# A change to a kernel

A Trainium2 kernel in raw Bass. Each change is traced through the code before it is run; then its result is given, and at the end why.

## The inputs

The reference program's inputs, by name, type and shape:

~~~text
L0_attn_x: float32 [1, 2048, 128]
L0_attn_Wq: float32 [128, 1024]
L0_attn_Wk: float32 [128, 1024]
L0_attn_Wv: float32 [128, 1024]
L0_attn_Wo: float32 [1024, 128]
L0_attn_W_feat: float32 [64, 128]
L0_ffn_Wr1: float32 [128, 32]
L0_ffn_br1: float32 [32]
L0_ffn_Wr2: float32 [32, 8]
L0_ffn_br2: float32 [8]
L0_ffn_Ws1: float32 [128, 512]
L0_ffn_bs1: float32 [512]
L0_ffn_Ws2: float32 [512, 128]
L0_ffn_bs2: float32 [128]
L0_ffn_We1: float32 [8, 128, 512]
L0_ffn_be1: float32 [8, 512]
L0_ffn_We2: float32 [8, 512, 128]
L0_ffn_be2: float32 [8, 128]
~~~

## The kernel

This version passes the check below. Parts that the changes do not touch are left out, as marked.

~~~python
from contextlib import ExitStack
import concourse.bass as bass
import concourse.mybir as mybir
F32 = mybir.dt.float32
F32R = mybir.dt.float32r
U32 = mybir.dt.uint32
I32 = mybir.dt.int32
ALU = mybir.AluOpType
ACT = mybir.ActivationFunctionType
AX = mybir.AxisListType
P = 128
HD = 64
NF = 128
HG = 4
NCHUNK = 16
UNIT = 4
TU = UNIT * P
EV = HD + 1
LN_EPS = 1e-5
EPS = 1e-6
def build(nc, x, Wq, Wk, Wv, Wo, W_feat, Wr1, br1, Wr2, br2, Ws1, bs1, Ws2, bs2, We1, be1, We2, be2, out):
    T, C = x.shape[1], x.shape[2]
    H = Wq.shape[1] // HD
    NG = H // HG
    GW = HG * HD
    NU = NCHUNK // UNIT
    R = Wr1.shape[1]
    E, _, I = We1.shape
    IB = I // P
    TOP = 2
    TILES = TOP * NCHUNK + E - 1
    SHIFT = P.bit_length() - 1
    RING = 3
# ... lines 34 to 36 left out
    x_slots = nc.dram_tensor("x_slots", (TILES * P, C), F32, kind="Internal").ap()
    y_slots = nc.dram_tensor("y_slots", (TILES * P, C), F32, kind="Internal").ap()
    with ExitStack() as ctx:
        def sb(name, shape, dt=F32):
            return ctx.enter_context(nc.sbuf_tensor(name, shape, dt))
        def sem(name):
            return ctx.enter_context(nc.semaphore(name))
# ... lines 44 to 49 left out
        mean_var = sb("mean_var", [P, NCHUNK, 2])
        rstd = sb("rstd", [P, NCHUNK])
        minus_half = sb("minus_half", [P, NCHUNK])
        minus_mean = sb("minus_mean", [P, NCHUNK])
        w_raw = sb("w_raw", [P, 3, GW])
        w_hi = sb("w_hi", [P, 3, GW], F32R)
# ... lines 56 to 66 left out
        places, used = {}, 0
        for name, size in (("probs", HG * P), ("k_tok", HG * NF), ("state", 2 * HG * EV), ("y", HG * HD), ("yT", 2 * P)):
            places[name] = slice(used, used + size)
            used += size
        small = sb("small", [P, used])
# ... lines 72 to 97 left out
        before = sb("before", [P, P])
# ... lines 99 to 116 left out
        EARLY = E + 1 - 4 * TU // I
        stack_hi = e1_hi[:, EARLY:, :].rearrange("p e i -> p (e i)").rearrange("p (s h t) -> p s h t", s=2, h=2)
        stack_lo = e1_lo[:, EARLY:, :].rearrange("p e i -> p (e i)").rearrange("p (s h t) -> p s h t", s=2, h=2)
        s1_rows = sb("s1_rows", [P, P])
        s1_b = sb("s1_b", [P, IB])
        e1_b = sb("e1_b", [P, E, I])
        squares = e1_b[:, 0:2, :]
        e2 = sb("e2", [P, E + 1, IB, C])
        acc = xn
        x_ring = sb("x_ring", [P, RING, C])
        y_ring = sb("y_ring", [P, RING, C])
        got = e1_raw[:, :, :].rearrange("p a (b k c) -> p (a b) k c", b=2, k=TOP)
        bank = [ctx.enter_context(nc.psum_tensor(f"bank{i}", [P, 512], F32)) for i in range(8)]
        PROJ, VY, FEAT, SCORE, KTOK, OUT, STATE = bank[0], bank[1], bank[2:4], bank[4], bank[5], bank[6], bank[7]
        x_in = [sem(f"x_in{i}") for i in range(NU)]
        w_in = [sem("wq_in"), sem("wk_in"), sem("wv_in")]
        wo_in, wf_in = sem("wo_in"), sem("wf_in")
        r_in, b_in, e2_in, bd_in, e1b_in = sem("r_in"), sem("b_in"), sem("e2_in"), sem("bd_in"), sem("e1b_in")
        e1_in = [sem("e1_in0"), sem("e1_in1")]
        out_done = sem("out_done")
        consts_done = sem("consts_done")
        bd_zero = sem("bd_zero")
        half_done = sem("half_done")
        var_done, eps_done, pow_done, rstd_done = sem("var_done"), sem("eps_done"), sem("pow_done"), sem("rstd_done")
        r_split = sem("r_split")
        w_hi_done = [sem("wq_hi_done"), sem("wk_hi_done"), sem("wv_hi_done")]
        w_split = [sem("wq_split"), sem("wk_split"), sem("wv_split")]
        hi_done = sem("hi_done")
        e1_split, late_split = sem("e1_split"), sem("late_split")
        xn_done, xn_half_done = sem("xn_done"), sem("xn_half_done")
        xt_ready, xhi_done, xlo_done = sem("xt_ready"), sem("xhi_done"), sem("xlo_done")
        dve = sem("dve")
        rh_ready, rh_done, lg_ready = sem("rh_ready"), sem("rh_done"), sem("lg_ready")
        lg_done, ex_done, d_done, e2x_done = sem("lg_done"), sem("ex_done"), sem("d_done"), sem("e2x_done")
        w_done, wt_ready, wt_done = sem("w_done"), sem("wt_ready"), sem("wt_done")
        wf_high, wf_split = sem("wf_high"), sem("wf_split")
        proj_ready = sem("proj_ready")
        q_high, q_low, squared, sq_high = sem("q_high"), sem("q_low"), sem("squared"), sem("sq_high")
        sq_low = [sem("sq0_low"), sem("sq1_low")]
        feat_ready, phi_done = sem("feat_ready"), sem("phi_done")
        score_ready, masked = sem("score_ready"), sem("masked")
        ktok_ready, ktok_done = sem("ktok_ready"), sem("ktok_done")
        outp_ready, y_done = sem("outp_ready"), sem("y_done")
        vy_ready, v_done, yt_ready, yt_done = sem("vy_ready"), sem("v_done"), sem("yt_ready"), sem("yt_done")
        den_done, lgs_done = sem("den_done"), sem("lgs_done")
        st_ready, st_done, s_added = sem("st_ready"), sem("st_done"), sem("s_added")
        chosen_done, rank_ready, rank_done, slots_done = sem("chosen_done"), sem("rank_ready"), sem("rank_done"), sem("slots_done")
        experts_done, zeroed = sem("experts_done"), sem("zeroed")
        scattered = [sem(f"scattered{u}") for u in range(NU)]
        tile_in = [sem(f"tile_in{i}") for i in range(RING)]
        h_ready, h_done = sem("h_ready"), sem("h_done")
        o_ready, o_done = sem("o_ready"), sem("o_done")
        t_ready, t_hi, t_lo = sem("t_ready"), sem("t_hi"), sem("t_lo")
        l1_ready, l1_biased, l1_done = sem("l1_ready"), sem("l1_biased"), sem("l1_done")
        ht_ready, ht_done = sem("ht_ready"), sem("ht_done")
        l2_ready, l2_done = sem("l2_ready"), sem("l2_done")
# ... lines 173 to 177 left out
        FEAT_AHEAD, PROJ_AHEAD = 4, 5
        KEPT = NCHUNK + FEAT_AHEAD
        def group_0(step, after, between):
            for i in range(-PROJ_AHEAD, NCHUNK):
                step(0, i, (0, KEPT))
                between(i)
            after(0)
        def slot_kept(step):
            step(1, -1, (KEPT, NG * NCHUNK))
        def other_groups(eng, step, after, between, first_chunk):
            slots = (KEPT, NG * NCHUNK)
            first_chunk()
            with eng.Fori(1, NG - 1) as g:
                for i in range(NCHUNK):
                    step(g, i, slots)
                after(g)
            for i in range(NCHUNK):
                step(NG - 1, i, slots)
                between(i)
            after(NG - 1)
        def proj_bank(i):
            return SCORE if i < 0 and (i + PROJ_AHEAD) % 2 else PROJ
        def ahead(g, i, by, slots):
            return not isinstance(g, int) or slots[0] <= g * NCHUNK + i + by < slots[1]
        HEADS = ((slice(0, HD), 0), (slice(HD, P), 1))
        def nothing(i):
            pass
        L1_AHEAD, X_AHEAD, LOAD_AHEAD = 2, RING, 2 * RING
        assert TILES > 2 * LOAD_AHEAD
        def over_tiles(eng, turn, shared_end, attention_start):
            for s in range(-LOAD_AHEAD, RING):
                turn(s, s % RING, s // RING)
                if s == -L1_AHEAD:
                    shared_end()
            with eng.Fori(1, (TILES - LOAD_AHEAD) // RING) as r:
                for k in range(RING):
                    turn(r * RING + k, k, r)
            for s in range(TILES - LOAD_AHEAD, TILES):
                turn(s, s % RING, s // RING)
                if s == TILES - 1 - L1_AHEAD:
                    attention_start()
        def within(s, by):
            return not isinstance(s, int) or 0 <= s + by < TILES
        RESPLIT = {9: (0, 14), 11: (1, 16), 12: (2, 16)}
        GATHERS = {i: (i // 3 * 4 + 2, i // 3 * 4 + 3) if i % 3 == 2 else (i // 3 * 4 + i % 3,) for i in range(NCHUNK // 4 * 3)}
        GATES = {12: (0,), 13: (1,), 14: (2, 3)}
        POOL_PARTS = tuple((u * UNIT, (u + 1) * UNIT) for u in range(NU - 1))
        DVE_PARTS = ((NCHUNK - UNIT, NCHUNK - 1), (NCHUNK - 1, NCHUNK))
        ROUTER = {-5: (0, 1), -4: (2, 3)}
        LOGITS = {-3: (0, 1), -2: (2,), -1: (3,)}
        RANK_STEP = 5
        WEIGHTS_STEP = NCHUNK - 2
        ZERO_DMAS = -(-TILES // NCHUNK)
        @block.sync
        def _(sp):
            for u in range(NU):
                sp.dma_start(x_sb[:, u * UNIT:(u + 1) * UNIT, :], x_d[:, u * UNIT:(u + 1) * UNIT, :]).then_inc(x_in[u], 16)
            for j, (src, arrived) in enumerate(((Wq, w_in[0]), (Wk, w_in[1]), (Wv, w_in[2]))):
                sp.dma_start(w_raw[:, j, :], src[:, 0:GW]).then_inc(arrived, 16)
            sp.wait_ge(bd_zero, 1)
            sp.dma_start(wr1[:, 0:R], Wr1).then_inc(r_in, 16)
            sp.dma_start(br1_c[:, :], br1.rearrange("(r a) -> r a", a=1)).then_inc(r_in, 16)
            sp.dma_start(wr2[0:R, :], Wr2).then_inc(r_in, 16)
            sp.dma_start(wr2[R:R + 1, :], br2.rearrange("(a e) -> a e", a=1)).then_inc(r_in, 16)
            sp.dma_start(wf_raw[0:HD, 0, :], W_feat).then_inc(wf_in, 16)
            sp.dma_start(wf_raw[HD:P, 1, :], W_feat).then_inc(wf_in, 16)
            sp.dma_start(wo[:, :, :], Wo.rearrange("(b p) c -> p b c", p=P)).then_inc(wo_in, 16)
            for j, src in enumerate((Wq, Wk, Wv)):
                sp.wait_ge(w_split[j], 1)
                sp.dma_start(w_raw[:, j, :], src[:, GW:2 * GW]).then_inc(w_in[j], 16)
            def first_layer(e):
                if e >= EARLY + 2:
                    sp.wait_ge(late_split, e - 1 - EARLY)
                elif e >= 2:
                    sp.wait_ge(e1_split, e - 1)
                sp.dma_start(e1_raw[:, e % 2, :], Ws1 if e == 0 else We1[e - 1]).then_inc(e1_in[e % 2], 16)
            first_layer(0)
            first_layer(1)
# ... lines 256 to 279 left out
            def turn(s, k, r):
                if within(s, LOAD_AHEAD):
                    if not isinstance(s, int) or s >= -X_AHEAD:
                        sp.wait_ge(t_ready, s + (X_AHEAD + 1))
                    sp.dma_start(x_ring[:, k, :], x_by_tile[:, bass.ds(s + LOAD_AHEAD, 1), :]).then_inc(tile_in[k], 16)
                if within(s, 0):
                    sp.wait_ge(l2_done, s + 1)
                    sp.dma_start(y_by_tile[:, bass.ds(s, 1), :], y_ring[:, k, :]).then_inc(stored[k], 16)
            over_tiles(sp, turn, lambda: None, lambda: None)
            with sp.Fori(1, NG - 1) as g:
                for j, src in enumerate((Wq, Wk, Wv)):
                    sp.wait_ge(w_split[j], g + 1)
                    sp.dma_start(w_raw[:, j, :], src[:, bass.ds((g + 1) * GW, GW)]).then_inc(w_in[j], 16)
            for parts, complete in ((POOL_PARTS, pool_res_done), (DVE_PARTS, res_done)):
                for j, (first, upto) in enumerate(parts):
                    sp.wait_ge(complete, j + 1)
                    sp.dma_start(out_d[:, first:upto, :], x_sb[:, first:upto, :]).then_inc(out_done, 16)
            sp.wait_ge(out_done, 16 * (len(POOL_PARTS) + len(DVE_PARTS)))
        @block.gpsimd
        def _(pool):
            nc.gpsimd.memset(ident[:, :], 0.0).then_inc(consts_done, 1)
            pool.wait_ge(consts_done, 1)
            nc.gpsimd.affine_select(out=ident[:, :], in_=ident[:, :], compare_op=ALU.not_equal, fill=1.0, base=0,
                                    pattern=[[-1, P]], channel_multiplier=1).then_inc(consts_done, 1)
            nc.gpsimd.memset(minus_half[:, :], -0.5)
            nc.gpsimd.memset(s1_rows[:, :], 0.0)
            nc.gpsimd.memset(wr1[:, :], 0.0).then_inc(bd_zero, 1)
            nc.gpsimd.memset(ones[:, :], 1.0)
            nc.gpsimd.memset(before[:, :], 1.0)
            nc.gpsimd.iota(iota_t[:, :, :], pattern=[[1, TILES], [0, E - 1]], base=0, channel_multiplier=0,
                           allow_small_or_imprecise_dtypes=True)
            nc.gpsimd.iota(iota_e[:, :, :], pattern=[[0, NCHUNK], [1, E]], base=0, channel_multiplier=0,
                           allow_small_or_imprecise_dtypes=True)
            nc.gpsimd.memset(causal[:, :], 1.0).then_inc(consts_done, 1)
            pool.wait_ge(consts_done, 3)
            nc.gpsimd.affine_select(out=causal[:, :], in_=causal[:, :], compare_op=ALU.is_ge, fill=0.0, base=0,
                                    pattern=[[1, P]], channel_multiplier=-1)
            for u in range(NU):
                part = slice(u * UNIT, (u + 1) * UNIT)
                pool.wait_ge(var_done, u + 1)
                nc.gpsimd.tensor_scalar(rstd[:, part], mean_var[:, part, 1], LN_EPS, None, ALU.add).then_inc(eps_done, 1)
                pool.wait_ge(eps_done, u + 1)
                nc.gpsimd.tensor_tensor(rstd[:, part], rstd[:, part], minus_half[:, part], ALU.pow).then_inc(pow_done, 1)
            nc.gpsimd.affine_select(out=before[:, :], in_=before[:, :], compare_op=ALU.is_gt, fill=0.0, base=0,
                                    pattern=[[1, P]], channel_multiplier=-1).then_inc(consts_done, 1)
            splits = [0]
            def split(hi, lo, raw):
                nc.gpsimd.tensor_copy(hi, raw).then_inc(hi_done, 1)
                splits[0] += 1
                pool.wait_ge(hi_done, splits[0])
                return nc.gpsimd.tensor_tensor(lo, raw, hi.bitcast(F32), ALU.subtract)
            pool.wait_ge(r_in, 64)
            split(wr1_hi, wr1_lo, wr1[:, :]).then_inc(r_split, 1)
            nc.gpsimd.memset(v1[:, :, :, :, HD:EV], 1.0).then_inc(consts_done, 1)
            pool.wait_ge(r_split, 1)
            pool.wait_ge(consts_done, 5)
            def step(g, i, slots):
                if ahead(g, i, PROJ_AHEAD, slots):
                    s = (i + PROJ_AHEAD) % 2
                    slot_end = g * NCHUNK + (i + PROJ_AHEAD + 1)
                    def low(rows, h):
                        return nc.gpsimd.tensor_tensor(stack_lo[rows, s, h, :], squares[rows, s, :],
                                                       stack_hi[rows, s, h, :].bitcast(F32), ALU.subtract)
                    if not isinstance(slot_end, int) or slot_end > 1:
                        pool.wait_ge(sq_low[0], slot_end - 1)
                        pool.wait_ge(sq_low[1], slot_end - 1)
                    pool.wait_ge(sq_high, slot_end * 2 - 1)
                    low(slice(HD, P), 0).then_inc(sq_low[0], 1)
                    if i >= 0:
                        pool.wait_ge(sq_low[0], slot_end)
                        pool.wait_ge(sq_high, slot_end * 2)
                        low(slice(0, HD), 1).then_inc(sq_low[1], 1)
            def scatter(k, n):
                nc.gpsimd.indirect_dma_start(x_slots, bass.IndirectOffsetOnAxis(ap=slot[:, k, n:n + 1], axis=0),
                                             xn[:, n, :], None).then_inc(scattered[n // UNIT], 16)
            SCATTER_STEP = RANK_STEP + 3
            def first_layer(e):
                pool.wait_ge(e1_in[e % 2], 16 * (e // 2 + 1))
                split(e1_hi[:, e, :], e1_lo[:, e, :], e1_raw[:, e % 2, :]).then_inc(e1_split, 1)
            def between(i):
                if -1 <= i < EARLY + 1:
                    pool.wait_ge(sq_low[0], i + PROJ_AHEAD + 1)
                    pool.wait_ge(sq_low[1], i + PROJ_AHEAD + 1)
                if i == -1:
                    nc.gpsimd.memset(s_sum[:, :, :], 0.0).then_inc(consts_done, 1)
                    pool.wait_ge(consts_done, 6)
                if i == 0:
                    nc.gpsimd.memset(be2_bd[:, :, :], 0.0).then_inc(bd_zero, 1)
                    pool.wait_ge(bd_zero, 2)
                if 1 <= i < EARLY + 1:
                    first_layer(i - 1)
                    pool.wait_ge(e1_split, i)
                if i >= SCATTER_STEP:
                    if i == SCATTER_STEP:
                        pool.wait_ge(slots_done, 1)
                        pool.wait_ge(zeroed, 16 * ZERO_DMAS)
                    n = i - SCATTER_STEP
                    for m in range(n, NCHUNK if i == NCHUNK - 1 else n + 1):
                        for k in range(TOP):
                            scatter(k, m)
                    if i + 1 + PROJ_AHEAD < KEPT:
                        pool.wait_ge(scattered[n // UNIT], 16 * TOP * (n % UNIT + 1))
            def after(g):
                pass
            group_0(step, after, between)
            def gather_chunks(i):
                for n in GATHERS.get(i, ()):
                    if n == 0:
                        for k in range(RING):
                            pool.wait_ge(stored[k], 16 * (TILES // RING))
                    if n >= 4:
                        pool.wait_ge(combined, n - 3)
                    for k in range(TOP):
                        nc.gpsimd.indirect_dma_start(got[:, n % 4, k, :], None, y_slots,
                                                     bass.IndirectOffsetOnAxis(ap=slot[:, k, n:n + 1], axis=0)).then_inc(gathered[n % 4], 16)
                for n in GATHERS.get(i, ()):
                    pool.wait_ge(gathered[n % 4], 16 * TOP * (n // 4 + 1))
            slot_kept(step)
            other_groups(pool, step, after, gather_chunks, lambda: None)
            for j, (first, upto) in enumerate(POOL_PARTS):
                part = slice(first, upto)
                pool.wait_ge(g_done, j + 1)
                pool.wait_ge(s_added, (NG - 1) * NCHUNK + upto)
                nc.gpsimd.tensor_tensor(s_sum[:, part, :], s_sum[:, part, :], acc[:, part, :], ALU.mult).then_inc(pool_m_done, 1)
                pool.wait_ge(pool_m_done, j + 1)
                nc.gpsimd.tensor_tensor(x_sb[:, part, :], x_sb[:, part, :], s_sum[:, part, :], ALU.add).then_inc(pool_res_done, 1)
        @block.tensor
        def _(pe):
            def mm3(dst, l_hi, l_lo, r_hi, r_lo, start=True, stop=True):
                nc.tensor.matmul(dst, l_hi, r_hi, start=start, stop=False)
                nc.tensor.matmul(dst, l_hi, r_lo, start=False, stop=False)
                return nc.tensor.matmul(dst, l_lo, r_hi, start=False, stop=stop)
# ... lines 412 to 419 left out
            def step(g, i, slots):
# ... lines 421 to 437 left out
                def feature(h):
                    j = n + FEAT_AHEAD
                    s = (i + FEAT_AHEAD) % 2
                    if h == 0:
                        pe.wait_ge(q_low, j + 1)
                    pe.wait_ge(sq_low[h], j + 1)
                    if not isinstance(j, int) or j > 0:
                        pe.wait_ge(phi_done, j * 2 + (h - 1))
                    mm3(FEAT[h][:, :], wf_hi[:, h, :], wf_lo[:, h, :], stack_hi[:, s, h, :],
                        stack_lo[:, s, h, :]).then_inc(feat_ready, 1)
                def project():
                    b = (i + PROJ_AHEAD) % UNIT
                    t0 = (i + PROJ_AHEAD) % NCHUNK // UNIT * TU
                    if b == 0 and t0 == 0:
                        pe.wait_ge(w_split[0], g + (i + PROJ_AHEAD) // NCHUNK + 1)
                    if b == 2 and t0 == 0:
                        pe.wait_ge(w_split[1], g + (i + PROJ_AHEAD) // NCHUNK + 1)
                    if i >= 2 - PROJ_AHEAD:
                        left = n + (PROJ_AHEAD if i >= 0 else PROJ_AHEAD - 1)
                        pe.wait_ge(q_low, left)
                    cols = slice(b % 2 * P, b % 2 * P + P)
                    mm3(proj_bank(i)[:, :], w_hi[:, b // 2, cols], w_lo[:, b // 2, cols], xT_hi[:, t0:t0 + TU],
                        xT_lo[:, t0:t0 + TU]).then_inc(proj_ready, 1)
                def values():
                    j = (i + FEAT_AHEAD) % NCHUNK
                    if j == 0:
                        pe.wait_ge(w_split[2], g + (i + FEAT_AHEAD) // NCHUNK + 1)
                    if i > -FEAT_AHEAD:
                        pe.wait_ge(v_done, n + FEAT_AHEAD)
                    last = mm3(VY[:, 0:GW], xT_hi[:, j * P:(j + 1) * P], xT_lo[:, j * P:(j + 1) * P],
                               w_hi[:, 2, :], w_lo[:, 2, :])
                    last.then_inc(vy_ready, 1)
# ... lines 470 to 515 left out
            def output(g, i, dst):
                pe.wait_ge(yt_done, g * NCHUNK + (i + 1))
                for p in range(2):
                    last = nc.tensor.matmul(dst[:, 384:384 + C], yT[:, p, :], wo[:, bass.ds(g * 2 + p, 1), :],
                                            start=(p == 0), stop=(p == 1))
                last.then_inc(st_ready, 1)
            def after(g):
                if not isinstance(g, int) or g > 0:
                    output(g, NCHUNK - 1, OUT)
# ... lines 525 to 555 left out
            def shared_first(u):
                for b in range(IB):
                    if u == 0 and b == 1:
                        output(0, NCHUNK - 1, OUT)
                    if u > 0:
                        pe.wait_ge(h_done, (u - 1) * IB + b + 1)
                    cols = slice(b * P, (b + 1) * P)
                    t = slice(u * TU, (u + 1) * TU)
                    mm3(bank[b][:, :], e1_hi[:, 0, cols], e1_lo[:, 0, cols], xT_hi[:, t], xT_lo[:, t]).then_inc(h_ready, 1)
            def shared_second(u):
                pe.wait_ge(h_done, (u + 1) * IB)
                if u >= 2:
                    pe.wait_ge(o_done, u - 1)
                dst = bank[4 + u % 2]
                nc.tensor.matmul(dst[:, :], wtokT[:, :], be2_bd[:, u * UNIT:(u + 1) * UNIT, :], start=True,
                                 stop=False, skip_group_check=True)
                for c in range(UNIT):
                    for b in range(IB):
                        last = nc.tensor.matmul(dst[:, c * P:(c + 1) * P], hid[:, u % 2, b, c * P:(c + 1) * P],
                                                e2[:, E, b, :], start=False, stop=(b == IB - 1), skip_group_check=True)
                last.then_inc(o_ready, 1)
# ... lines 577 to 593 left out
            def expert_of(k):
                return pe.snap(experts[k], min_val=0, max_val=E - 1)
            def turn(s, k, r):
                if within(s, 0):
                    if isinstance(s, int) and s == 0:
                        pe.wait_ge(o_done, NU)
                    pe.wait_ge(l1_done, s + 1)
# ... lines 601 to 603 left out
                if within(s, X_AHEAD):
                    if not isinstance(s, int) or s > -X_AHEAD:
                        pe.wait_ge(t_lo, s + X_AHEAD)
                    pe.wait_ge(tile_in[k], (r + X_AHEAD // RING + 1) * 16)
# ... lines 608 to 629 left out
        def _(act):
            def normalise(u):
                act.wait_ge(rstd_done, u + 1)
                for n in range(u * UNIT + UNIT // 2, (u + 1) * UNIT):
                    last = nc.scalar.activation(xn[:, n, :], x_sb[:, n, :], ACT.Identity, bias=minus_mean[:, n:n + 1],
                                                scale=rstd[:, n:n + 1])
                last.then_inc(xn_half_done, 1)
            def high_part(u):
                act.wait_ge(xt_ready, u + 1)
                nc.scalar.copy(xT_hi[:, u * TU:(u + 1) * TU], bank[u][:, :]).then_inc(xhi_done, 1)
            normalise(0)
            normalise(1)
            high_part(0)
            normalise(2)
            act.wait_ge(w_in[0], 16)
            nc.scalar.copy(w_hi[:, 0, :], w_raw[:, 0, :]).then_inc(w_hi_done[0], 1)
            high_part(1)
            normalise(3)
            high_part(2)
            high_part(3)
            for j in range(1, 3):
                act.wait_ge(w_in[j], 16)
                nc.scalar.copy(w_hi[:, j, :], w_raw[:, j, :]).then_inc(w_hi_done[j], 1)
            act.wait_ge(r_in, 64)
            router_bank = [bank[5], bank[6], bank[7], bank[5]]
            def step(g, i, slots):
                n = g * NCHUNK + i
                if i in RESPLIT and (not isinstance(g, int) or g == 0):
                    j, readers = RESPLIT[i]
                    act.wait_ge(w_in[j], g * 16 + 32)
                    act.wait_ge(vy_ready if j == 2 else proj_ready, g * NCHUNK + readers)
                    nc.scalar.copy(w_hi[:, j, :], w_raw[:, j, :]).then_inc(w_hi_done[j], 1)
                if 0 <= i < NCHUNK - 1:
                    act.wait_ge(ktok_ready, g * (NCHUNK - 1) + (i + 1))
                    nc.scalar.copy(k_tok[:, :, :], KTOK[:, :]).then_inc(ktok_done, 1)
                def features(h):
                    b, u = i % UNIT, (i + FEAT_AHEAD) // UNIT % 2
                    act.wait_ge(feat_ready, n * 2 + (2 * FEAT_AHEAD + h + 1))
                    nc.scalar.activation(phi[:, u, b // 2, b % 2 * 2 + h, :], FEAT[h][:, :], ACT.Exp).then_inc(phi_done, 1)
                def values():
                    act.wait_ge(vy_ready, n + FEAT_AHEAD + 1)
                    if i >= 0:
                        act.wait_ge(yt_ready, n + 1)
                    if i == -FEAT_AHEAD:
                        act.wait_ge(consts_done, 5)
                    nc.scalar.copy(v1[:, (i + FEAT_AHEAD) // UNIT % 2, i % UNIT, :, 0:HD],
                                   VY[:, 0:GW].rearrange("p (h d) -> p h d", d=HD)).then_inc(v_done, 1)
                if ahead(g, i, PROJ_AHEAD, slots):
                    s = (i + PROJ_AHEAD) % 2
                    act.wait_ge(proj_ready, n + PROJ_AHEAD + 1)
                    nc.scalar.activation(squares[HD:P, s, :], proj_bank(i)[0:HD, :], ACT.Square)
                    nc.scalar.activation(squares[0:HD, s, :], proj_bank(i)[HD:P, :], ACT.Square).then_inc(squared, 1)
                    act.wait_ge(squared, n + PROJ_AHEAD + 1)
                    nc.scalar.copy(stack_hi[HD:P, s, 0, :], squares[HD:P, s, :]).then_inc(sq_high, 1)
                    nc.scalar.copy(stack_hi[0:HD, s, 1, :], squares[0:HD, s, :]).then_inc(sq_high, 1)
                    if i >= 0:
                        for rows, h in HEADS:
                            last = nc.scalar.copy(stack_hi[rows, s, h, :], proj_bank(i)[rows, :])
                        last.then_inc(q_high, 1)
                if i < 0 and ahead(g, i, FEAT_AHEAD, slots):
                    values()
                if ahead(g, i, FEAT_AHEAD, slots):
                    features(0)
                    features(1)
                    if i >= 0:
                        values()
                if i >= 0:
                    act.wait_ge(yt_ready, n + 1)
                    nc.scalar.copy(yT[:, :, :], VY[:, GW:2 * GW]).then_inc(yt_done, 1)
            def after(g):
                pass
            def between(i):
                for u in ROUTER.get(i, ()):
                    act.wait_ge(rh_ready, u + 1)
                    nc.scalar.activation(hr[0:R, u * TU:(u + 1) * TU], router_bank[u][0:R, :], ACT.Relu,
                                         bias=br1_c[:, :]).then_inc(rh_done, 1)
                if i == WEIGHTS_STEP:
                    act.wait_ge(wt_ready, 1)
                    nc.scalar.copy(wtokT[:, :], KTOK[:, 0:P])
                    nc.scalar.copy(s1_b[:, :], KTOK[:, P:P + IB]).then_inc(wt_done, 1)
                if i == 1:
                    act.wait_ge(lgs_done, 1)
                    nc.scalar.activation(gate[:, :, :], gate[:, :, :], ACT.Exp).then_inc(ex_done, 1)
                if i == 3:
                    act.wait_ge(d_done, 1)
                    nc.scalar.activation(row2[:, :], row2[:, :], ACT.Exp, scale=0.5).then_inc(e2x_done, 1)
            group_0(step, after, between)
            act.wait_ge(wt_done, 1)
            for u in range(NU):
                for b in range(IB):
                    act.wait_ge(h_ready, u * IB + b + 1)
                    nc.scalar.activation(hid[:, u % 2, b, :], bank[b][:, :], ACT.Silu,
                                         bias=s1_b[:, b:b + 1]).then_inc(h_done, 1)
            def turn(s, k, r):
                if within(s, 0):
                    act.wait_ge(ht_ready, s + 1)
                    for half in range(2):
                        b = slice(half * IB // 2, (half + 1) * IB // 2)
                        nc.scalar.copy(hT_tile[:, b, :], bank[4][:, b.start * P:b.stop * P]).then_inc(ht_done, 1)
                if within(s, X_AHEAD):
                    act.wait_ge(t_ready, s + (X_AHEAD + 1))
                    nc.scalar.copy(xg_hi[:, k, :], bank[3][:, 0:P]).then_inc(t_hi, 1)
                if within(s, L1_AHEAD):
                    kk = (k + L1_AHEAD) % RING
                    act.wait_ge(l1_biased, s + (L1_AHEAD + 1))
                    nc.scalar.activation(h_tile[:, kk, :], h_tile[:, kk, :], ACT.Silu).then_inc(l1_done, 1)
            over_tiles(act, turn, lambda: None, lambda: None)
            slot_kept(step)
            def gate_steps(i):
                for u in GATES.get(i, ()):
                    act.wait_ge(combined, (u + 1) * UNIT)
                    part = slice(u * UNIT, (u + 1) * UNIT)
                    nc.scalar.activation(acc[:, part, :], acc[:, part, :], ACT.Silu).then_inc(g_done, 1)
            other_groups(act, step, after, gate_steps, lambda: None)
        @block.vector
        def _(vec):
            chain = [0]
            def link(ins):
                chain[0] += 1
                ins.then_inc(dve, 1)
                vec.wait_ge(dve, chain[0])
            nc.vector.memset(wf_raw[HD:P, 0, :], -0.5)
            nc.vector.memset(wf_raw[0:HD, 1, :], -0.5)
            nc.vector.memset(hr[R:R + 1, :], 1.0).then_inc(half_done, 1)
            def moments(u):
                vec.wait_ge(x_in[u], 16)
                for n in range(u * UNIT, (u + 1) * UNIT):
                    last = nc.vector.bn_stats(stats[:, n, :], x_sb[:, n, :])
                link(last)
                for n in range(u * UNIT, (u + 1) * UNIT):
                    last = nc.vector.bn_aggr(mean_var[:, n, :], stats[:, n, :])
                last.then_inc(var_done, 1)
            def scale(u):
                part = slice(u * UNIT, (u + 1) * UNIT)
                vec.wait_ge(pow_done, u + 1)
                nc.vector.scalar_tensor_tensor(minus_mean[:, part], mean_var[:, part, 0], -1.0, rstd[:, part],
                                               ALU.mult, ALU.mult).then_inc(rstd_done, 1)
                for n in range(u * UNIT, u * UNIT + UNIT // 2):
                    last = nc.vector.tensor_scalar(xn[:, n, :], x_sb[:, n, :], mean_var[:, n, 0:1], rstd[:, n:n + 1],
                                                   ALU.subtract, ALU.mult)
                last.then_inc(xn_done, 1)
            def low_part(u):
                vec.wait_ge(xhi_done, u + 1)
                t = slice(u * TU, (u + 1) * TU)
                nc.vector.tensor_tensor(xT_lo[:, t], bank[u][:, :], xT_hi[:, t].bitcast(F32),
                                        ALU.subtract).then_inc(xlo_done, 1)
            moments(0)
            moments(1)
            scale(0)
            moments(2)
# ... lines 780 to 783 left out
            scale(3)
            vec.wait_ge(w_hi_done[0], 1)
            nc.vector.tensor_tensor(w_lo[:, 0, :], w_raw[:, 0, :], w_hi[:, 0, :].bitcast(F32),
                                    ALU.subtract).then_inc(w_split[0], 1)
            for u in range(1, NU):
# ... lines 789 to 794 left out
            for j in range(1, 3):
                vec.wait_ge(w_hi_done[j], 1)
                nc.vector.tensor_tensor(w_lo[:, j, :], w_raw[:, j, :], w_hi[:, j, :].bitcast(F32),
                                        ALU.subtract).then_inc(w_split[j], 1)
            def step(g, i, slots):
                n = g * NCHUNK + i
                if i in RESPLIT and (not isinstance(g, int) or g == 0):
                    j = RESPLIT[i][0]
                    vec.wait_ge(w_hi_done[j], g + 2)
                    nc.vector.tensor_tensor(w_lo[:, j, :], w_raw[:, j, :], w_hi[:, j, :].bitcast(F32),
                                            ALU.subtract).then_inc(w_split[j], 1)
                if i >= 0:
                    vec.wait_ge(score_ready, n + 1)
                    nc.vector.tensor_tensor(probs[:, :, :], SCORE[:, :].rearrange("p (h q) -> p h q", q=P),
                                            causal[:, :].unsqueeze(1).to_broadcast([P, HG, P]), ALU.mult).then_inc(masked, 1)
                def stack_q():
                    s = (i + PROJ_AHEAD) % 2
                    if i < 0:
                        vec.wait_ge(squared, n + PROJ_AHEAD + 1)
                        for rows, h in HEADS:
                            last = nc.vector.tensor_copy(stack_hi[rows, s, h, :], proj_bank(i)[rows, :])
                        last.then_inc(q_high, 1)
                    vec.wait_ge(q_high, n + PROJ_AHEAD + 1)
                    for rows, h in HEADS:
                        last = nc.vector.tensor_tensor(stack_lo[rows, s, h, :], proj_bank(i)[rows, :],
                                                       stack_hi[rows, s, h, :].bitcast(F32), ALU.subtract)
                    last.then_inc(q_low, 1)
                if i < 0 and ahead(g, i, PROJ_AHEAD, slots):
                    stack_q()
                    s = (i + PROJ_AHEAD) % 2
                    vec.wait_ge(sq_high, (n + PROJ_AHEAD + 1) * 2)
                    nc.vector.tensor_tensor(stack_lo[0:HD, s, 1, :], squares[0:HD, s, :],
                                            stack_hi[0:HD, s, 1, :].bitcast(F32), ALU.subtract).then_inc(sq_low[1], 1)
                if i >= 0:
                    vec.wait_ge(outp_ready, n + 1)
                    o = OUT[:, 0:HG * EV].rearrange("p (h e) -> p h e", e=EV)
                    nc.vector.tensor_scalar(den[:, :], o[:, :, HD], NF * EPS, None, ALU.add).then_inc(den_done, 1)
                    vec.wait_ge(den_done, n * 2 + 1)
                    nc.vector.reciprocal(den[:, :], den[:, :]).then_inc(den_done, 1)
                    vec.wait_ge(den_done, n * 2 + 2)
                    nc.vector.tensor_tensor(y[:, :, :], o[:, :, 0:HD], den[:, :].unsqueeze(2).to_broadcast([P, HG, HD]),
                                            ALU.mult).then_inc(y_done, 1)
                    if ahead(g, i, PROJ_AHEAD, slots):
                        stack_q()
                    vec.wait_ge(st_ready, g * (NCHUNK + 1) + (i + 1))
                    if i > 0:
                        gather(i - 1, STATE)
                    if i < NCHUNK - 1:
                        new, old = state[:, (i + 1) % 2, :, :], state[:, i % 2, :, :]
                        delta = STATE[:, 0:HG * EV].rearrange("p (h e) -> p h e", e=EV)
                        if i == 0:
                            nc.vector.tensor_copy(new, delta).then_inc(st_done, 1)
                        else:
                            vec.wait_ge(st_done, g * (NCHUNK - 1) + i)
                            nc.vector.tensor_tensor(new, delta, old, ALU.add).then_inc(st_done, 1)
            def gather(i, src):
                nc.vector.tensor_tensor(s_sum[:, i, :], src[:, 384:384 + C], s_sum[:, i, :], ALU.add).then_inc(s_added, 1)
            def after(g):
                vec.wait_ge(st_ready, g * (NCHUNK + 1) + (NCHUNK + 1))
                gather(NCHUNK - 1, OUT)
            def bc(a, k=E):
                return a.unsqueeze(2).to_broadcast([P, NCHUNK, k])
            def between(i):
# ... lines 858 to 862 left out
                if i == 0:
                    vec.wait_ge(lg_done, 1)
                    link(nc.vector.tensor_reduce(row1[:, :], gate[:, :, :], AX.X, ALU.max))
                    nc.vector.tensor_tensor(gate[:, :, :], gate[:, :, :], bc(row1[:, :]), ALU.subtract).then_inc(lgs_done, 1)
                if i == 2:
                    vec.wait_ge(ex_done, 1)
                    link(nc.vector.tensor_reduce(row1[:, :], gate[:, :, :], AX.X, ALU.add))
                    link(nc.vector.reciprocal(row1[:, :], row1[:, :]))
                    link(nc.vector.tensor_tensor(gate[:, :, :], gate[:, :, :], bc(row1[:, :]), ALU.mult))
                    for n in range(NCHUNK):
                        last = nc.vector.max(top[:, n, :], gate[:, n, :])
                    link(last)
                    nc.vector.tensor_tensor(row2[:, :], top[:, :, 1], top[:, :, 0], ALU.subtract).then_inc(d_done, 1)
                if i == 3:
                    for n in range(NCHUNK):
                        last = nc.vector.max_index(top_at[:, n, :], top[:, n, :], gate[:, n, :])
                    link(last)
                    link(nc.vector.tensor_copy(top_e[:, :, :], top_at[:, :, 0:2]))
                if i == 4:
                    vec.wait_ge(e2x_done, 1)
                    link(nc.vector.tensor_scalar(row1[:, :], row2[:, :], 1.0, None, ALU.add))
                    link(nc.vector.reciprocal(tp[:, 0, :], row1[:, :]))
                    nc.vector.tensor_tensor(tp[:, 1, :], tp[:, 0, :], row2[:, :], ALU.mult)
                    for k in range(TOP):
                        last = nc.vector.tensor_tensor(chosen[:, k, :, :], iota_e[:, :, :], bc(top_e[:, :, k]), ALU.is_equal)
                    link(last)
                    nc.vector.tensor_tensor(wtmp[:, :, :], chosen[:, 0, :, :], chosen[:, 1, :, :], ALU.add).then_inc(chosen_done, 1)
                if i == RANK_STEP:
                    vec.wait_ge(rank_ready, 1)
                    nc.vector.tensor_copy(ranks[:, :, :, :], KTOK[:, 0:2 * P]).then_inc(rank_done, 1)
                    vec.wait_ge(rank_done, 1)
                    for e in range(E):
                        last = nc.vector.tensor_tensor_scan(upto[:, :, e], ones[:, 0:NCHUNK], ranks[:, 1, :, e], 0.0,
                                                            ALU.mult, ALU.add)
                    link(last)
                    link(nc.vector.tensor_scalar(count_i[:, :], upto[:, NCHUNK - 1, :], float(P - 1), None, ALU.add))
                    link(nc.vector.tensor_scalar(count_i[:, :], count_i[:, :], SHIFT, None, ALU.arith_shift_right))
# ... lines 900 to 913 left out
                if i == RANK_STEP + 3:
# ... lines 915 to 920 left out
                    link(last)
                    nc.vector.tensor_tensor(wtok[:, :, :], chosen[:, 0, :, :], chosen[:, 1, :, :], ALU.add).then_inc(w_done, 1)
            vec.wait_ge(consts_done, 5)
            group_0(step, after, between)
# ... lines 925 to 931 left out
            def expert_sum(u):
                vec.wait_ge(scattered[u], 16 * TOP * UNIT)
                vec.wait_ge(o_ready, u + 1)
                nc.vector.tensor_tensor(acc[:, u * UNIT:(u + 1) * UNIT, :],
                                        bank[4 + u % 2][:, :].rearrange("p (n c) -> p n c", c=C),
                                        bs2_b[:, :].unsqueeze(1).to_broadcast([P, UNIT, C]), ALU.add).then_inc(o_done, 1)
            for u in range(NU - 1):
                expert_sum(u)
            vec.wait_ge(experts_done, 1)
            vec.wait_ge(e1b_in, 16)
            def turn(s, k, r):
                if within(s, L1_AHEAD):
                    kk = (k + L1_AHEAD) % RING
                    of = nc.vector.value_load(expert[0:1, bass.ds(s + L1_AHEAD, 1)], min_val=0, max_val=E - 1)
                    vec.wait_ge(l1_ready, s + (L1_AHEAD + 1))
                    nc.vector.tensor_tensor(h_tile[:, kk, :], bank[kk][:, :], e1_b[:, bass.ds(of, 1), :], ALU.add).then_inc(l1_biased, 1)
                if within(s, X_AHEAD):
                    vec.wait_ge(t_hi, s + (X_AHEAD + 1))
# ... lines 950 to 958 left out
            def finish(j):
                first, upto = DVE_PARTS[j]
                part = slice(first, upto)
                vec.wait_ge(s_added, (NG - 1) * NCHUNK + upto)
                nc.vector.tensor_tensor(s_sum[:, part, :], s_sum[:, part, :], acc[:, part, :], ALU.mult).then_inc(m_done, 1)
                vec.wait_ge(m_done, j + 1)
                nc.vector.tensor_tensor(x_sb[:, part, :], x_sb[:, part, :], s_sum[:, part, :], ALU.add).then_inc(res_done, 1)
            def combine(i):
                for n in GATHERS.get(i - 1, ()):
                    vec.wait_ge(gathered[n % 4], 16 * TOP * (n // 4 + 1))
                    link(nc.vector.scalar_tensor_tensor(acc[:, n, :], got[:, n % 4, 0, :], tp[:, 0, n:n + 1],
                                                        acc[:, n, :], ALU.mult, ALU.add))
                    nc.vector.scalar_tensor_tensor(acc[:, n, :], got[:, n % 4, 1, :], tp[:, 1, n:n + 1],
                                                   acc[:, n, :], ALU.mult, ALU.add).then_inc(combined, 1)
                if i == NCHUNK - 1:
                    vec.wait_ge(g_done, NU)
                    finish(0)
            other_groups(vec, step, after, combine, lambda: None)
            finish(1)
NAMES = ['L0_attn_x', 'L0_attn_Wq', 'L0_attn_Wk', 'L0_attn_Wv', 'L0_attn_Wo', 'L0_attn_W_feat',
         'L0_ffn_Wr1', 'L0_ffn_br1', 'L0_ffn_Wr2', 'L0_ffn_br2', 'L0_ffn_Ws1', 'L0_ffn_bs1', 'L0_ffn_Ws2',
         'L0_ffn_bs2', 'L0_ffn_We1', 'L0_ffn_be1', 'L0_ffn_We2', 'L0_ffn_be2']
def kernel(**inputs):
# ... lines 982 to 986 left out
    for name in NAMES:
        a = np.ascontiguousarray(inputs[name])
        arrays[name] = a
        args.append(nc.dram_tensor(name, a.shape, mybir.dt.from_np(a.dtype), kind="ExternalInput").ap())
    shape = arrays['L0_attn_x'].shape
    out = nc.dram_tensor("out", shape, F32, kind="ExternalOutput").ap()
# ... lines 993 to 995 left out
~~~

## The check

Each version is built for the chip and then run in the instruction-level simulator with its race detector on. The run must end, and the outputs must be finite and agree with the reference within bounds. A version can fail by a data race, a semaphore race, a deadlock, NaN or inf, wrong values, a read of memory that it has not written, or a refusal by the build. The simulator fills memory that was never written with NaN and refuses most reads of bytes that still belong to an earlier tile.

## Change 1, to the kernel above

~~~diff
--- before.py
+++ after.py
@@ -137,7 +137,7 @@
         consts_done = sem("consts_done")
         bd_zero = sem("bd_zero")
         half_done = sem("half_done")
-        var_done, eps_done, pow_done, rstd_done = sem("var_done"), sem("eps_done"), sem("pow_done"), sem("rstd_done")
+        var_done, pow_done, rstd_done = sem("var_done"), sem("pow_done"), sem("rstd_done")
         r_split = sem("r_split")
         w_hi_done = [sem("wq_hi_done"), sem("wk_hi_done"), sem("wv_hi_done")]
         w_split = [sem("wq_split"), sem("wk_split"), sem("wv_split")]
@@ -151,7 +151,8 @@
         w_done, wt_ready, wt_done = sem("w_done"), sem("wt_ready"), sem("wt_done")
         wf_high, wf_split = sem("wf_high"), sem("wf_split")
         proj_ready = sem("proj_ready")
-        q_high, q_low, squared, sq_high = sem("q_high"), sem("q_low"), sem("squared"), sem("sq_high")
+        q_high, q_low, squared = sem("q_high"), sem("q_low"), sem("squared")
+        sq_high = [sem("sq0_high"), sem("sq1_high")]
         sq_low = [sem("sq0_low"), sem("sq1_low")]
         feat_ready, phi_done = sem("feat_ready"), sem("phi_done")
         score_ready, masked = sem("score_ready"), sem("masked")
@@ -317,8 +318,6 @@
             for u in range(NU):
                 part = slice(u * UNIT, (u + 1) * UNIT)
                 pool.wait_ge(var_done, u + 1)
-                nc.gpsimd.tensor_scalar(rstd[:, part], mean_var[:, part, 1], LN_EPS, None, ALU.add).then_inc(eps_done, 1)
-                pool.wait_ge(eps_done, u + 1)
                 nc.gpsimd.tensor_tensor(rstd[:, part], rstd[:, part], minus_half[:, part], ALU.pow).then_inc(pow_done, 1)
             nc.gpsimd.affine_select(out=before[:, :], in_=before[:, :], compare_op=ALU.is_gt, fill=0.0, base=0,
                                     pattern=[[1, P]], channel_multiplier=-1).then_inc(consts_done, 1)
@@ -331,6 +330,10 @@
             pool.wait_ge(r_in, 64)
             split(wr1_hi, wr1_lo, wr1[:, :]).then_inc(r_split, 1)
             nc.gpsimd.memset(v1[:, :, :, :, HD:EV], 1.0).then_inc(consts_done, 1)
+            for j in range(1, 3):
+                pool.wait_ge(w_in[j], 16)
+                nc.gpsimd.tensor_copy(w_hi[:, j, :], w_raw[:, j, :]).then_inc(w_hi_done[j], 1)
+            pool.wait_ge(w_hi_done[2], 1)
             pool.wait_ge(r_split, 1)
             pool.wait_ge(consts_done, 5)
             def step(g, i, slots):
@@ -343,11 +346,11 @@
                     if not isinstance(slot_end, int) or slot_end > 1:
                         pool.wait_ge(sq_low[0], slot_end - 1)
                         pool.wait_ge(sq_low[1], slot_end - 1)
-                    pool.wait_ge(sq_high, slot_end * 2 - 1)
+                    pool.wait_ge(sq_high[0], slot_end)
                     low(slice(HD, P), 0).then_inc(sq_low[0], 1)
                     if i >= 0:
                         pool.wait_ge(sq_low[0], slot_end)
-                        pool.wait_ge(sq_high, slot_end * 2)
+                        pool.wait_ge(sq_high[1], slot_end - (PROJ_AHEAD if isinstance(g, int) and g == 0 else PROJ_AHEAD + 1))
                         low(slice(0, HD), 1).then_inc(sq_low[1], 1)
             def scatter(k, n):
                 nc.gpsimd.indirect_dma_start(x_slots, bass.IndirectOffsetOnAxis(ap=slot[:, k, n:n + 1], axis=0),
@@ -647,9 +650,6 @@
             normalise(3)
             high_part(2)
             high_part(3)
-            for j in range(1, 3):
-                act.wait_ge(w_in[j], 16)
-                nc.scalar.copy(w_hi[:, j, :], w_raw[:, j, :]).then_inc(w_hi_done[j], 1)
             act.wait_ge(r_in, 64)
             router_bank = [bank[5], bank[6], bank[7], bank[5]]
             def step(g, i, slots):
@@ -680,9 +680,9 @@
                     nc.scalar.activation(squares[HD:P, s, :], proj_bank(i)[0:HD, :], ACT.Square)
                     nc.scalar.activation(squares[0:HD, s, :], proj_bank(i)[HD:P, :], ACT.Square).then_inc(squared, 1)
                     act.wait_ge(squared, n + PROJ_AHEAD + 1)
-                    nc.scalar.copy(stack_hi[HD:P, s, 0, :], squares[HD:P, s, :]).then_inc(sq_high, 1)
-                    nc.scalar.copy(stack_hi[0:HD, s, 1, :], squares[0:HD, s, :]).then_inc(sq_high, 1)
+                    nc.scalar.copy(stack_hi[HD:P, s, 0, :], squares[HD:P, s, :]).then_inc(sq_high[0], 1)
                     if i >= 0:
+                        nc.scalar.copy(stack_hi[0:HD, s, 1, :], squares[0:HD, s, :]).then_inc(sq_high[1], 1)
                         for rows, h in HEADS:
                             last = nc.scalar.copy(stack_hi[rows, s, h, :], proj_bank(i)[rows, :])
                         last.then_inc(q_high, 1)
@@ -758,7 +758,9 @@
                 link(last)
                 for n in range(u * UNIT, (u + 1) * UNIT):
                     last = nc.vector.bn_aggr(mean_var[:, n, :], stats[:, n, :])
-                last.then_inc(var_done, 1)
+                link(last)
+                part = slice(u * UNIT, (u + 1) * UNIT)
+                nc.vector.tensor_scalar(rstd[:, part], mean_var[:, part, 1], LN_EPS, None, ALU.add).then_inc(var_done, 1)
             def scale(u):
                 part = slice(u * UNIT, (u + 1) * UNIT)
                 vec.wait_ge(pow_done, u + 1)
@@ -822,7 +824,7 @@
                 if i < 0 and ahead(g, i, PROJ_AHEAD, slots):
                     stack_q()
                     s = (i + PROJ_AHEAD) % 2
-                    vec.wait_ge(sq_high, (n + PROJ_AHEAD + 1) * 2)
+                    link(nc.vector.tensor_copy(stack_hi[0:HD, s, 1, :], squares[0:HD, s, :]))
                     nc.vector.tensor_tensor(stack_lo[0:HD, s, 1, :], squares[0:HD, s, :],
                                             stack_hi[0:HD, s, 1, :].bitcast(F32), ALU.subtract).then_inc(sq_low[1], 1)
                 if i >= 0:
~~~

### Trace

1. The hunks, in order.
 - `eps_done` is dropped from the semaphores.
 - `sq_high` becomes a list of two, so the number of semaphores is unchanged.
 - The Pool LayerNorm loop loses its `tensor_scalar` add and the `eps_done` wait.
 - Pool gains two copies, `w_raw[:, j, :]` to `w_hi[:, j, :]` for j = 1, 2, then a wait on `w_hi_done[2]`.
 - Pool `step` waits `sq_high[0]` at `slot_end`, and `sq_high[1]` at `slot_end` minus 5 or 6.
 - ACT loses its first copies of `w_hi` for j = 1, 2.
 - ACT writes `stack_hi[0:HD, s, 1, :]` only for i >= 0.
 - DVE `moments` links `bn_aggr` and then writes `rstd`.
 - DVE `step` for i < 0 makes that `stack_hi` copy itself, through `link`.

2. Leftover names. Printed users of `eps_done` were the declaration and the two removed Pool lines. Printed users of `sq_high` were the ACT copies, the Pool waits and the DVE wait, and all are rewritten. The left-out parts of the PE `step` are not visible; the printed `feature` waits only `q_low`, `sq_low` and `phi_done`.

3. LayerNorm, u = 0. DVE runs four `bn_aggr` and `link(last)` waits for the last one, so the add does not read stale statistics. The Trainium skill's Vector engine page warns that the drain between two Vector instructions does not make a read-after-write safe; the wait inside `link` is the needed semaphore. The add then writes `rstd[:, 0:4]` and increments `var_done` to 1. Pool waits 1 and raises the same bytes to the power in place. `scale(0)` waits `pow_done` 1. For u = 3 the values are 4 and 4, on columns 12:16. The `mean_var` reads in `scale` lie behind the linked `bn_aggr`. Operands are `[P, 4]` SBUF fp32, legal on Vector. `minus_half` was set by Pool before the third `consts_done` increment, which Pool awaits ahead of the loop.

4. Could the `dve` counter be thrown off by the extra links? `chain[0]` counts at trace time, and each link waits for its own number. The new `step` link sits under `i < 0`, reached only from `group_0` and `step(1, -1, ...)`, both outside `Fori`. No register loop repeats a fixed number. Four links are added in `moments`, five in group 0 and one for the kept slot.

5. First copies of `w_hi`. Pool waits `w_in[1]` and `w_in[2]` at 16, copies, and increments each `w_hi_done[j]` to 1. DVE waits 1, subtracts, and increments `w_split[j]`. SP reloads `w_raw[:, j, :]` only after `w_split[j]` 1, which follows both the Pool read and the DVE read. A Pool copy from F32 to F32R is the form `split` already uses on `wr1_hi`. PE reads of `w_hi` lie behind `w_split[j]`.

6. Two engines now increment `w_hi_done[j]`. Can ACT's later increment meet the wait meant for Pool's? ACT in RESPLIT waits `w_in[j]` at 32. That value needs the second DMA, which needs `w_split[j]` 1, which needs DVE past `w_hi_done[j]` 1. So the value goes 1 by Pool, then 2 by ACT, and DVE's RESPLIT wait at `g + 2` = 2 meets only ACT's increment. Pool's own wait `w_hi_done[2]` 1 also precedes ACT's second increment: ACT needs `vy_ready` 16 at i = 12, and PE arrives there through features needing Pool's `sq_low[0]`, incremented after that wait. Ordered on both sides.

7. Does the new Pool position form a cycle? Pool reaches the copies after four `var_done` waits, `r_in` 64 and `hi_done` 1. SP issues the `r_in` loads after `bd_zero` 1, given earlier by Pool. DVE's printed moments and adds themselves wait only for `x_in` and its own links, and the printed `scale(0)` ahead of `moments(2)` waits for `pow_done` 1, which Pool gives after `var_done` 1. Pool's prefix needs nothing from the projections. DVE lines 780-783 and 789-794 are left out, but the printed Pool prefix never waits for anything past `moments` there. No cycle shows.

8. `sq_high[0]`. ACT increments it once for every slot: 1 at i = -5, 20 at i = 14, 21 in the kept slot (g = 1, i = -1). Pool waits `slot_end`: 1, 20, 21. Equal each time.

9. `sq_high[1]`. ACT increments it only for i >= 0.
 - Group 0: i = 0..14 gives 1..15. Pool at i = 0 has `slot_end` 6 and waits 1; at i = 14, `slot_end` 20 and waits 15. At i = 15 the slot is 20, not below `KEPT` = 20, so both skip.
 - Kept slot: neither increment nor wait, since i < 0.
 - g = 1, i = 0: `slot_end` 22, minus 6 is 16, and ACT's next value is 16.
 - Middle, register g: the wait is g*16 + i against an increment numbered g*16 + i.
 - Last slot: `slot_end` = NG*16, wait NG*16 - 6, equal to the slots less six negative ones.

10. The DVE copy for i < 0. It reads `squares[0:HD, s, :]`; `stack_q()` ran first and waited `squared` at `n + 6`, incremented by the Square writing those very rows. The link completes the copy before the subtraction reads `stack_hi`. Both subtraction inputs start at partition 0, so the Vector engine page's quadrant hang does not apply. The output is an F32R slice, as in `stack_q`.

11. Write-after-read on `stack_hi[0:HD, s, 1, :]`. Slot 2 (i = -3) reuses s = 0 from slot 0. PE ran feature(1) of slot 0 in step -4, before project of slot 2 in step -3. The Trainium skill's tensor page says matmuls complete in program order, so `proj_ready` 3 follows that reader; ACT awaits it before `squared` 3, and DVE follows. At i = 0 ACT writes slot 5 over DVE's slot 3: feature of slot 3 in step -1 waited `sq_low[1]` 4, and `proj_ready` 6 comes later.

12. Can ACT overwrite `squares` under the DVE copy? `q_low` is incremented before the copy, so it alone protects nothing. ACT's slot 2 Squares need `proj_ready` 3, which is behind feature(1) of slot 0, which waited `sq_low[1]` 1, incremented after the copy and subtraction. Closed. Kept slot 20 to slot 22: feature of slot 20 at g = 1, i = 0 waits `sq_low[1]` 21 before project of slot 22.

13. `sq_low[1]` is shared by DVE and Pool. Pool waits 5 before incrementing to 6. DVE's 21st follows `squared` 21, behind `proj_ready` 21, behind feature(1) of slot 19 having waited 20. Dropping the `sq_high` wait removes no needed order.

14. Weighing: every count agrees and every moved write has an ordering chain. The riskiest new access is the DVE write of `stack_hi[0:HD, s, 1, :]`, closed by `vec.wait_ge(squared, n + PROJ_AHEAD + 1)` together with the link. Remaining doubt lies in left-out lines. The forecast is a pass.

Verdict before the run: it passes the check (chance of passing: 92 in 100).

### Result

The version passed the check.

## Why change 1 passed

A near version failed with a semaphore race:

~~~text
SemaphoreRace: Activation (I-4432) increments semaphore 156:sq1_high from 5 to 6 and is not ordered after DVE (I-5744)'s wait for it >= 5, which can be met by DVE (I-5742) (incremented it to 5) and also by this update: on hardware the wait may pass after either.
~~~

From that version to this one:

~~~diff
--- before.py
+++ after.py
@@ -351,5 +351,5 @@
                     if i >= 0:
                         pool.wait_ge(sq_low[0], slot_end)
-                        pool.wait_ge(sq_high[1], slot_end)
+                        pool.wait_ge(sq_high[1], slot_end - (PROJ_AHEAD if isinstance(g, int) and g == 0 else PROJ_AHEAD + 1))
                         low(slice(0, HD), 1).then_inc(sq_low[1], 1)
             def scatter(k, n):
@@ -825,6 +825,5 @@
                     stack_q()
                     s = (i + PROJ_AHEAD) % 2
-                    nc.vector.tensor_copy(stack_hi[0:HD, s, 1, :], squares[0:HD, s, :]).then_inc(sq_high[1], 1)
-                    vec.wait_ge(sq_high[1], n + PROJ_AHEAD + 1)
+                    link(nc.vector.tensor_copy(stack_hi[0:HD, s, 1, :], squares[0:HD, s, :]))
                     nc.vector.tensor_tensor(stack_lo[0:HD, s, 1, :], squares[0:HD, s, :],
                                             stack_hi[0:HD, s, 1, :].bitcast(F32), ALU.subtract).then_inc(sq_low[1], 1)
~~~

The place most likely to break is the hand-over of `stack_hi[0:HD, s, 1, :]` from DVE (`i < 0`) to ACT (`i >= 0`).

In the near version both engines incremented `sq_high[1]`. DVE made increments 1 to 5 in group 0, the last at i = -1, and then waited for 5. ACT made the sixth at i = 0. ACT's prerequisite there is `proj_ready` 6. The printed PE waits on that path need `q_low` 5, which `stack_q()` gives before the DVE copy, and `sq_low[1]` 4 from the step before. Neither follows DVE's wait for 5 or the DVE copy whose increment to 5 that wait counts, which matches the message: the update "from 5 to 6 and is not ordered after DVE (I-5744)'s wait for it >= 5". The deciding rule behind that message: an increment that could also meet a wait must be ordered after it or after the increments that the wait counts.

Here `link(nc.vector.tensor_copy(...))` moves DVE's completion onto `dve`, which in the printed code only `link` increments and waits on. `sq_high[1]` is left with ACT as its only incrementer and Pool as its only printed waiter. Pool's count then drops the DVE slots: `slot_end` minus 5 in group 0 (6 - 5 = 1 at i = 0), minus 6 afterwards because of the kept slot (22 - 6 = 16 at g = 1, i = 0), equal to ACT's running count.

On a chip. No chip run of this version is shown, and a pass in the simulator leaves that open.

The trace in hindsight. The forecast was right. Steps 9, 10 and 4 decided it: ACT alone raises `sq_high[1]`, Pool's values 1, 15 and 16 match ACT's increments, and DVE completes its copy through `link`, with five such links in group 0 and one for the kept slot. Steps 2 and 7 noted left-out PE and DVE lines. Step 13 named the `sq_low[1]` increments it checked but not PE's wait for 5 against Pool's increment to 6; that increment is safe, because Pool itself waits for `sq_low[1]` 5 first and so comes after the increments that PE's wait counts. The trace did not name the shared `sq_high[1]` as the hazard that this split avoids.

To carry over. When part of a producer's work moves to another engine, check whether both engines now increment one semaphore that is waited on at the hand-over, and order the increment that the wait does not count after that wait or after the increments that it counts, or separate the semaphores. If they are separated, recount the remaining waits for the first, kept and looped slots.
